# A change to a kernel

A Trainium2 kernel in raw Bass. Each change is traced through the code before it is run; then its result is given, and at the end why.

## The inputs

From the reference program:

~~~python
kernel_name = 'mk_prb_d1_jaxref_r8_487780'
_drawn_inputs = setup_inputs
def setup_inputs(seed: int=0):
    np.random.seed(seed)
    _w = jnp.asarray
    def _L0_attn_setup():
        import jax, jax.numpy as jnp
        import numpy as np
        B, S, H = (2, 1024, 128)
        NUM_HEADS = 16
        HEAD_DIM = H // NUM_HEADS
        KERNEL = 7
        DILATION = 1
        SCALE = 1.0 / np.sqrt(HEAD_DIM)
        key = jax.random.key(seed)
        ks = jax.random.split(key, 9)
        init = 0.02
        return {'hidden_states': jax.random.normal(ks[0], (B, S, H), dtype=jnp.float32), 'w_q': jax.random.normal(ks[1], (H, H), dtype=jnp.float32) * init, 'b_q': jnp.zeros((H,), dtype=jnp.float32), 'w_k': jax.random.normal(ks[2], (H, H), dtype=jnp.float32) * init, 'b_k': jnp.zeros((H,), dtype=jnp.float32), 'w_v': jax.random.normal(ks[3], (H, H), dtype=jnp.float32) * init, 'b_v': jnp.zeros((H,), dtype=jnp.float32), 'w_o': jax.random.normal(ks[4], (H, H), dtype=jnp.float32) * init, 'b_o': jnp.zeros((H,), dtype=jnp.float32)}
    _L0_attn_in = _L0_attn_setup()
    def _L0_ffn_setup():
        import jax, jax.numpy as jnp
        import numpy as np
        E = 8
        K = 2
        R = 64
        ALPHA = 128.0
        SCALING = ALPHA / R
        key = jax.random.key(seed)
        k0, k1, k2, k3 = jax.random.split(key, 4)
        B, S, D = (4, 512, 128)
        x = jax.random.normal(k0, (B, S, D), jnp.float32)
        Wg = jax.random.normal(k1, (E, D), jnp.float32) * 0.02
        bg = jnp.zeros((E,), jnp.float32)
        W1 = jax.random.normal(k2, (E, R, D), jnp.float32) * (1.0 / np.sqrt(D))
        W2 = jax.random.normal(k3, (E, D, R), jnp.float32) * 0.02
        return {'x': x, 'Wg': Wg, 'bg': bg, 'W1': W1, 'W2': W2}
    _L0_ffn_in = _L0_ffn_setup()
    _d = {'L0_attn_hidden_states': _L0_attn_in['hidden_states'], 'L0_attn_w_q': _L0_attn_in['w_q'], 'L0_attn_b_q': _L0_attn_in['b_q'], 'L0_attn_w_k': _L0_attn_in['w_k'], 'L0_attn_b_k': _L0_attn_in['b_k'], 'L0_attn_w_v': _L0_attn_in['w_v'], 'L0_attn_b_v': _L0_attn_in['b_v'], 'L0_attn_w_o': _L0_attn_in['w_o'], 'L0_attn_b_o': _L0_attn_in['b_o'], 'L0_ffn_Wg': _L0_ffn_in['Wg'], 'L0_ffn_bg': _L0_ffn_in['bg'], 'L0_ffn_W1': _L0_ffn_in['W1'], 'L0_ffn_W2': _L0_ffn_in['W2']}
    _x0 = _d['L0_attn_hidden_states']
    _d['L0_attn_hidden_states'] = jax.random.normal(jax.random.fold_in(jax.random.key(seed), 1), (16, 512, 128), dtype=_x0.dtype)
    del _x0
    return _d
def setup_inputs(seed=0):
    import zlib
    import numpy as np
    out = dict(_drawn_inputs(seed))
    spreads = {'L0_attn_b_q': (0.0, 0.8),
     'L0_attn_b_k': (0.0, 0.8),
     'L0_attn_b_v': (0.0, 0.333),
     'L0_attn_b_o': (0.0, 0.1),
     'L0_ffn_bg': (0.0, 0.1)}
    factors = {'L0_attn_w_q': 8.0, 'L0_attn_w_k': 8.0, 'L0_attn_w_v': 2.969}
    for name, (base, spread) in spreads.items():
        noise = np.random.default_rng([zlib.crc32(name.encode()), seed]).standard_normal(out[name].shape)
        drawn = base * np.exp(spread * noise) if base else spread * noise
        out[name] = jnp.asarray(drawn.astype(out[name].dtype))
    for name, factor in factors.items():
        out[name] = (out[name] * factor).astype(out[name].dtype)
    return out
~~~

## The kernel

This version passes the check below. Parts that the changes do not touch are left out, as marked.

~~~python
import numpy as np
import concourse.bass as bass
from concourse import mybir
from contextlib import ExitStack
BATCH, SEQ, DIM = 16, 512, 128
HEADS, HEAD_DIM = 16, 8
WINDOW, REACH = 7, 3
EXPERTS, RANK = 8, 64
SCALING = 128.0 / RANK
SCALE = HEAD_DIM ** -0.5
EPS = 1e-5
P = 128
TOKENS = BATCH * SEQ
PER = TOKENS // P
PARTS = SEQ // PER
HALO = 2 * REACH
SLOTS = PER + HALO
GROUP = 8
GROUPS = PER // GROUP
HALF = GROUP // 2
V0 = 2 * GROUP
K0 = V0 + 2 * GROUP + REACH
PLACES = K0 + SLOTS
HD = HALF * DIM
WH = WINDOW * HEADS
HW = HALF * HEADS
CHUNKS = EXPERTS * RANK // P
PER_CHUNK = P // RANK
GW = GROUP * EXPERTS
C_IDENT = 0
C_TIE = C_IDENT + P
C_EDGE = C_TIE + GW
C_NORM = C_EDGE + 2
NORM_CONSTANTS = (DIM / 4, 1 / DIM, EPS, -0.5)
C_KEEP = C_NORM + GROUP * len(NORM_CONSTANTS)
C_SEL = C_KEEP
C_ONES = C_SEL + CHUNKS * P
C_ALL = C_ONES + P
NEVER = -1e30
TAKEN = -3e38
W_ALL = 3 * DIM + EXPERTS
B_PROJ = W_ALL - DIM
B_ALL = B_PROJ + DIM
NORM_STEPS = 10
TOP_FIRST, TOP_STEPS = 12, 17
def constants():
    c = np.zeros((P, C_ALL), np.float32)
    c[:, C_IDENT:C_IDENT + P] = np.eye(P)
    c[:, C_TIE:C_TIE + GW] = np.tile(np.arange(EXPERTS, 0, -1), GROUP)
# ... lines 50 to 59 left out
    return c
def past(n, least):
    return not isinstance(n, int) or n >= least
def projected(n, j):
    return HALO + n * GROUP + j + 1
def attention_and_experts(nc, x, w_proj, b_proj, bv, wo, bo, w1, w2, const, out):
    f32, f32r = mybir.dt.float32, mybir.dt.float32r
    ALU, ACT, AX = mybir.AluOpType, mybir.ActivationFunctionType, mybir.AxisListType.X
# ... lines 68 to 70 left out
    with ExitStack() as ctx:
        def sb(name, shape, dt=f32):
            return ctx.enter_context(nc.sbuf_tensor(name, shape, dt))
        def pb(name):
            return ctx.enter_context(nc.psum_tensor(name, [P, 512], f32))
        def sem(name):
            return ctx.enter_context(nc.semaphore(name))
        X = sb("X", [P, PER, DIM])
        KV = sb("KV", [P, PLACES, DIM])
        KV_end = sb("KV_end", [P, 2, REACH, DIM])
# ... lines 81 to 96 left out
        prod = [sb(f"prod{h}", [P, WINDOW, HD]) for h in range(2)]
        sc = [sb(f"sc{h}", [P, WINDOW, HW]) for h in range(2)]
        smax = [sb(f"smax{h}", [P, HW]) for h in range(2)]
        ssum = [sb(f"ssum{h}", [P, HW]) for h in range(2)]
        srec = [sb(f"srec{h}", [P, HW]) for h in range(2)]
        scT = sb("scT", [P, HD])
        oT_sb = [sb(f"oT_sb{h}", [P, HD]) for h in range(2)]
        hid = sb("hid", [P, 2 * CHUNKS, HD])
        hidg = sb("hidg", [P, 2 * CHUNKS, HD])
        logit = sb("logit", [P, GROUP, EXPERTS])
        g_top = sb("g_top", [P, 4, GROUP])
        g_dif = sb("g_dif", [P, GW])
# ... lines 109 to 111 left out
        g_exp = sb("g_exp", [P, GW])
# ... lines 113 to 126 left out
        XH = early(P, HALO, DIM)
# ... lines 128 to 134 left out
        front = [pb("front0"), pb("front1")]
        gbank = [pb("gbank0"), pb("gbank1")]
        chain = [pb("chain0"), pb("chain1")]
        ybank = [pb("ybank0"), pb("ybank1")]
        ident = const_sb[:, C_IDENT:C_IDENT + P]
        tie = const_sb[:, C_TIE:C_TIE + GW]
        edge = [const_sb[:, C_EDGE:C_EDGE + 1], const_sb[:, C_EDGE + 1:C_EDGE + 2]]
# ... lines 142 to 160 left out
        s_xlo = sem("s_xlo")
        s_qkv = sem("s_qkv")
        s_qkv_sb = sem("s_qkv_sb")
        s_top = sem("s_top")
        s_gexp = sem("s_gexp")
        s_gate = sem("s_gate")
# ... lines 167 to 170 left out
        s_hid = sem("s_hid")
        s_hidg = sem("s_hidg")
        s_qk = sem("s_qk")
        s_scT = sem("s_scT")
        s_scT_sb = sem("s_scT_sb")
# ... lines 176 to 178 left out
        s_dif = sem("s_dif")
# ... lines 180 to 183 left out
        s_pv = sem("s_pv")
# ... lines 185 to 187 left out
        s_y = sem("s_y")
        s_res = sem("s_res")
# ... lines 190 to 193 left out
        def spread(a, *dims):
            return bass.AP(a.tensor, a.offset, [list(a.ap[0]), *map(list, dims)])
# ... lines 196 to 216 left out
        def _(pool):
# ... lines 218 to 251 left out
            def probabilities(t, h):
                pool.wait_ge(s_rec, 2 * t + h + 1)
                nc.gpsimd.tensor_tensor(sc[h][:], sc[h][:],
                                        spread(srec[h][:, 0:1], [0, WINDOW], [1, HW]),
                                        ALU.mult).then_inc(s_prob, 1)
            def body(t, attend=True, ahead=True):
                if ahead:
                    scale_and_shift(t + 3, GROUP)
                if attend:
                    for h in range(2):
                        probabilities(t, h)
            scale_and_shift(0, HALO)
            scale_and_shift(1, GROUP)
            body(-1, attend=False)
            with pool.Fori(0, GROUPS - 2) as t:
                body(t)
            body(GROUPS - 2, ahead=False)
            body(GROUPS - 1, ahead=False)
        @block.scalar
        def _(act):
            act.dma_start(const_sb[:], const[:, 0:C_KEEP]).then_inc(s_const, 16)
# ... lines 273 to 281 left out
            def normalise(stage, row, count):
                act.wait_ge(s_norm, stage + 1)
                if past(stage, 1):
                    act.wait_ge(s_xT, 2 * stage)
                for j in range(count):
                    last = act.activation(xn[:, j, :], row(j), ACT.Identity,
                                          bias=shift[:, j:j + 1], scale=rstd[:, j:j + 1])
                last.then_inc(s_xn, 1)
            def group_normalise(n):
                normalise(n + 1, lambda j: X[:, bass.ds(n * GROUP + j, 1), :], GROUP)
            def high_part(stage, counts):
                for h, count in enumerate(counts):
                    act.wait_ge(s_xT, 2 * stage + h + 1)
                    act.activation(x_hi[:, h * HALF:h * HALF + count, :],
                                   front[h][:, 0:count * P], ACT.Copy).then_inc(s_xhi, 1)
            def halo_in():
                for j in range(HALO):
                    act.wait_ge(s_qkv, j + 1)
                    if j < REACH:
                        dst = spread(KV[:, V0 + j, 0:1], [(K0 - V0) * DIM, 2], [1, DIM])
                    else:
                        dst = KV_end[:, :, j - REACH, :]
                    act.activation(dst, front[j % 2][:, 0:2 * DIM].rearrange("p (c n) -> p c n", c=2),
                                   ACT.Copy).then_inc(s_qkv_sb, 1)
            def group_in(n):
                for j in range(GROUP):
                    act.wait_ge(s_qkv, projected(n, j))
                    if j == 0 and past(n, 2):
                        act.wait_ge(s_pv, 2 * n - 2)
                        act.wait_ge(s_qk, 2 * n - 2)
                    v = KV[:, bass.ds(n * GROUP + (V0 + REACH + j), 1), :]
                    act.activation(spread(v, [(K0 - V0) * DIM, 2], [1, DIM]),
                                   front[j % 2][:, 0:2 * DIM].rearrange("p (c n) -> p c n", c=2), ACT.Copy)
                    act.activation(KV[:, bass.ds(n * GROUP + j, 1), :],
                                   front[j % 2][:, 2 * DIM:3 * DIM], ACT.Copy)
                    if j == 0 and past(n, 1):
                        act.wait_ge(s_top, TOP_STEPS * (n - 1) + 2)
                    act.activation(logit[:, j, :], front[j % 2][:, 3 * DIM:W_ALL], ACT.Copy)\
                        .then_inc(s_qkv_sb, 1)
            def hidden(n, chunks):
                for i in chunks:
                    act.wait_ge(s_h, 2 * CHUNKS * n + i + 1)
                    if past(n, 1):
                        act.wait_ge(s_hidg, 2 * CHUNKS * (n - 1) + i + 1)
                    act.activation(hid[:, i, :], front[i % 2][:], ACT.Gelu).then_inc(s_hid, 1)
            def gates_in(n):
                if past(n, 1):
                    act.wait_ge(s_gb, 2 * CHUNKS * n)
                for h in range(2):
                    act.wait_ge(s_gT, 2 * n + h + 1)
                    act.activation(gT[0:2 * EXPERTS, h * HD:(h + 1) * HD],
                                   gbank[h][0:2 * EXPERTS, :], ACT.Copy).then_inc(s_gT_sb, 1)
            def exponentials(t, h):
                act.wait_ge(s_dif, 2 * t + h + 1)
                act.activation(sc[h][:], sc[h][:], ACT.Exp, scale=SCALE).then_inc(s_exp, 1)
            def attention_in(t, h):
                act.wait_ge(s_oT, 2 * t + h + 1)
                act.activation(oT_sb[h][:], chain[h][:], ACT.Copy).then_inc(s_oT_sb, 1)
            def body(t, attend=True, after=True, ahead=True):
                u = t + 1
                if after:
                    group_in(u)
                else:
                    act.wait_ge(s_pv, 2 * t)
                    act.wait_ge(s_qk, 2 * t)
                    end = spread(KV[:, V0 + REACH + PER, 0:1], [(K0 - V0) * DIM, 2], [1, REACH * DIM])
                    act.activation(end, KV_end[:].rearrange("p c j n -> p c (j n)"), ACT.Copy)\
                        .then_inc(s_qkv_sb, 1)
                if attend:
                    act.wait_ge(s_scT, t + 1)
                    act.activation(scT[0:WH, :], chain[0][0:WH, :], ACT.Copy).then_inc(s_scT_sb, 1)
                if after:
                    act.wait_ge(s_top, TOP_STEPS * u + 2)
                    if past(u, 1):
                        act.wait_ge(s_gate, u)
                    act.activation(g_exp[:], g_dif[:], ACT.Exp).then_inc(s_gexp, 1)
                if attend:
                    exponentials(t, 0)
                if ahead:
                    group_normalise(t + 2)
                if attend:
                    exponentials(t, 1)
                if after:
                    hidden(u, (0, 1))
                    gates_in(u)
                    hidden(u, range(2, 2 * CHUNKS))
                if attend:
                    attention_in(t, 0)
                if ahead:
                    high_part(t + 3, (HALF, HALF))
                if attend:
                    attention_in(t, 1)
            normalise(0, lambda j: XH[:, j, :], HALO)
            high_part(0, (HALF, HALO - HALF))
            group_normalise(0)
            halo_in()
            high_part(1, (HALF, HALF))
            body(-1, attend=False)
            with act.Fori(0, GROUPS - 2) as t:
                body(t)
            body(GROUPS - 2, ahead=False)
            body(GROUPS - 1, after=False, ahead=False)
        @block.vector
        def _(dve):
            nc.vector.memset(bias_r[:].bitcast(f32), 0.0).then_inc(s_zero, 1)
            nc.vector.memset(gT[:].bitcast(f32), 0.0).then_inc(s_zero, 1)
            def low_part(stage, counts):
                for h, count in enumerate(counts):
                    dve.wait_ge(s_xhi, 2 * stage + h + 1)
                    rows = slice(h * HALF, h * HALF + count)
                    nc.vector.tensor_tensor(x_lo[:, rows, :],
                                            front[h][:, 0:count * P].rearrange("p (j n) -> p j n", n=P),
                                            x_hi[:, rows, :].bitcast(f32), ALU.subtract).then_inc(s_xlo, 1)
            def statistics(stage, row, count):
                if past(stage, 1):
                    dve.wait_ge(s_norm, stage)
                for j in range(count):
                    last = nc.vector.bn_stats(st6[:, j, :], row(j))
                    yield
                last.then_inc(s_stat, 1)
            def group_statistics(n):
                dve.wait_ge(s_x, 16 * (n + 1))
                yield from statistics(n + 1, lambda j: X[:, bass.ds(n * GROUP + j, 1), :], GROUP)
# ... lines 405 to 429 left out
            def weigh(n):
# ... lines 431 to 446 left out
                nc.vector.tensor_tensor(gates[:, :, EXPERTS:2 * EXPERTS], by_token(g_sel2[:]),
                                        gates[:, :, 0:EXPERTS].bitcast(f32), ALU.subtract)\
                    .then_inc(s_gate, 1)
                assert step[0] == TOP_STEPS
            def products(t, h, last):
                if h == 0:
                    dve.wait_ge(s_qkv_sb, projected(t, GROUP - 1))
                else:
                    dve.wait_ge(s_qkv_sb, projected(t + 1, 0 if last else REACH - 1))
                if past(t, 1):
                    dve.wait_ge(s_oT, 2 * t + h - 1)
                slot = t * GROUP + h * HALF
                q = KV[:, bass.ds(slot, HALF), :]
                nc.vector.tensor_tensor(
                    spread(prod[h][:, 0, 0:1], [DIM, WINDOW], [WINDOW * DIM, HALF], [1, DIM]),
                    spread(q, [0, WINDOW], [DIM, HALF], [1, DIM]),
                    spread(windows(K0, slot), [DIM, WINDOW], [DIM, HALF], [1, DIM]),
                    ALU.mult).then_inc(s_qk, 1)
            def scores(t):
                dve.wait_ge(s_qk, 2 * t + 2)
                if past(t, 1):
                    dve.wait_ge(s_oT_sb, 2 * t)
                nc.vector.tensor_reduce(chain[1][:, 0:HALF * WH],
                                        spread(prod[1][:, 0, 0:1], [HEAD_DIM, HALF * WH], [1, HEAD_DIM]),
                                        AX, ALU.add).then_inc(s_score[1], 1)
            def less_maximum(t, h, first, last):
                dve.wait_ge(s_score[h], t + 1)
                s = chain[h][:, 0:HALF * WH]
                masks = []
                if first and h == 0:
                    masks = [(j, 0, REACH - j, 0) for j in range(REACH)]
                if last and h == 1:
                    masks = [(HALF - 1 - i, WINDOW - REACH + i, WINDOW, 1) for i in range(REACH)]
                for i, (j, a, b, side) in enumerate(masks):
                    part = s[:, j * WH + a * HEADS:j * WH + b * HEADS]
# ... lines 482 to 494 left out
            def total(t, h):
                dve.wait_ge(s_exp, 2 * t + h + 1)
                nc.vector.tensor_reduce(ssum[h][:], spread(sc[h][:, 0, 0:1], [1, HW], [HW, WINDOW]),
                                        AX, ALU.add).then_inc(s_sum, 1)
                dve.wait_ge(s_sum, 2 * t + h + 1)
                nc.vector.reciprocal(srec[h][:], ssum[h][:]).then_inc(s_rec, 1)
            def weighted(t, h):
                dve.wait_ge(s_prob, 2 * t + h + 1)
                nc.vector.tensor_tensor(
                    spread(prod[h][:, 0, 0:1], [HD, WINDOW], [HEAD_DIM, HW], [1, HEAD_DIM]),
                    spread(sc[h][:, 0, 0:1], [HW, WINDOW], [1, HW], [0, HEAD_DIM]),
                    spread(windows(V0, t * GROUP + h * HALF), [DIM, WINDOW], [HEAD_DIM, HW], [1, HEAD_DIM]),
                    ALU.mult).then_inc(s_pv, 1)
            def gate(n, pair):
                for i in (2 * pair, 2 * pair + 1):
                    dve.wait_ge(s_hid, 2 * CHUNKS * n + i + 1)
                    dve.wait_ge(s_gb, 2 * CHUNKS * n + i + 1)
                    if i % CHUNKS == 0 and past(n, 1):
                        dve.wait_ge(s_w2, 2 * (n - 1) + i // CHUNKS + 1)
                    nc.vector.tensor_tensor(hidg[:, i, :], hid[:, i, :], gbank[i % 2][:],
                                            ALU.mult).then_inc(s_hidg, 1)
            def result(t, h):
                dve.wait_ge(s_y, 2 * t + h + 1)
                xs = X[:, bass.ds(t * GROUP + h * HALF, HALF), :]
                nc.vector.tensor_tensor(xs, xs, ybank[h][:].rearrange("p (j n) -> p j n", j=HALF),
                                        ALU.add).then_inc(s_res, 1)
            def body(t, attend=True, after=True, ahead=True, first=False, last=False):
                if after:
                    low_part(t + 2, (HALF, HALF))
                if attend:
                    products(t, 0, last)
                    gate(t, 3)
                    if not first:
                        for h in range(2):
                            result(t - 1, h)
                    products(t, 1, last)
                rest = group_statistics(t + 2) if ahead else iter(())
                if after:
                    choose(t + 1, lambda: next(rest, None))
                for _ in rest:
                    pass
                if attend:
                    less_maximum(t, 0, first, last)
                    scores(t)
                    less_maximum(t, 1, first, last)
                    total(t, 0)
                if after:
                    weigh(t + 1)
                if attend:
                    total(t, 1)
                if after:
                    gate(t + 1, 0)
                if attend:
                    weighted(t, 0)
                if after:
                    gate(t + 1, 1)
                if attend:
                    weighted(t, 1)
                if after:
                    gate(t + 1, 2)
            prep = [0]
            def prepared(ins, wait=False):
                prep[0] += 1
                ins.then_inc(s_prep, 1)
                if wait:
                    dve.wait_ge(s_prep, prep[0])
# ... lines 561 to 579 left out
            low_part(0, (HALF, HALO - HALF))
            prepared(nc.vector.tensor_copy(bv_rep, spread(bv_col, [0, 64])))
            assert prep[0] == PREP_BV
            split(w1_hi[:], w1_lo[:], w1_raw, s_w1, 16)
            prepared(nc.vector.tensor_copy(sel_r[:], const_raw[:, 0:CHUNKS * P]))
            dve.wait_ge(s_bvo, 1)
            full = slice(B_PROJ, B_ALL)
            prepared(nc.vector.tensor_tensor(bias_raw[:, full], gbank[1][0:64, 0:DIM], bias_raw[:, full],
                                             ALU.add), wait=True)
            prepared(nc.vector.tensor_copy(bias_hi[:, full], bias_raw[:, full]), wait=True)
            prepared(nc.vector.tensor_copy(bias_r[0:1, full], bias_hi[0:1, full].bitcast(f32)))
            prepared(nc.vector.tensor_tensor(bias_r[32:33, full], bias_raw[32:33, full],
                                             bias_hi[32:33, full].bitcast(f32), ALU.subtract))
            assert prep[0] == PREP_ALL
            body(-1, attend=False)
            body(0, first=True)
            with dve.Fori(1, GROUPS - 2) as t:
                body(t)
            body(GROUPS - 2, ahead=False)
            body(GROUPS - 1, after=False, ahead=False, last=True)
            for h in range(2):
                result(GROUPS - 1, h)
        @block.tensor
        def _(pe):
            def transposes(stage, counts):
                pe.wait_ge(s_xn, stage + 1)
                for h, count in enumerate(counts):
                    if isinstance(stage, int) and stage == 1:
                        pe.wait_ge(s_qkv_sb, HALO - 1 + h)
                    elif past(stage, 2):
                        pe.wait_ge(s_hid, 2 * CHUNKS * (stage - 1) - 1 + h)
                    for j in range(count):
                        last = nc.tensor.transpose(front[h][:, j * P:(j + 1) * P],
                                                   xn[:, h * HALF + j, :], ident)
                    last.then_inc(s_xT, 1)
            def project(n, count, width):
                for j in range(count):
                    if j % HALF == 0:
                        pe.wait_ge(s_xlo, 2 * (n + 1) + (2 if j or count > HALF else 1))
                    if j >= 2:
                        pe.wait_ge(s_qkv_sb, projected(n, j - 2) if past(n, 0) else j - 1)
                    bank = front[j % 2]
                    nc.tensor.matmul(bank[:, DIM:width], ones_r[:], bias_r[:, 0:width - DIM],
                                     start=True, stop=False, skip_group_check=True)
                    for a, b in ((x_hi, wp_lo), (x_lo, wp_hi), (x_hi, wp_hi)):
                        last = nc.tensor.matmul(bank[:, 0:width], a[:, j, :], b[:, 0:width], start=False,
                                                stop=a is x_hi and b is wp_hi, skip_group_check=True)
                    last.then_inc(s_qkv, 1)
# ... lines 628 to 638 left out
            def scores(t):
                pe.wait_ge(s_scT_sb, t + 1)
                for j in range(HALF):
                    last = nc.tensor.transpose(chain[0][:, j * WH:(j + 1) * WH],
                                               scT[0:WH, j * P:(j + 1) * P], ident[0:WH, 0:WH])
                last.then_inc(s_score[0], 1)
            def experts_out(t, h):
                pe.wait_ge(s_hidg, 2 * CHUNKS * t + (h + 1) * CHUNKS)
                if past(t, 1):
                    pe.wait_ge(s_res, 2 * t + h - 1)
                nc.tensor.matmul(ybank[h][:], ones_r[:], spread(bias_r[:, B_PROJ:B_PROJ + 1], [0, HALF], [1, DIM]),
                                 start=True, stop=False, skip_group_check=True)
                for j in range(HALF):
                    for m in range(CHUNKS):
                        last = nc.tensor.matmul(ybank[h][:, j * DIM:(j + 1) * DIM],
                                                hidg[:, h * CHUNKS + m, j * P:(j + 1) * P],
                                                w2_sb[:, m, :],
                                                start=False, stop=False, skip_group_check=True)
                last.then_inc(s_w2, 1)
            def hidden(n, chunks):
                for i in chunks:
                    if i < 2:
                        pe.wait_ge(s_qkv_sb, projected(n, GROUP - 2 + i))
                    else:
                        pe.wait_ge(s_hid, 2 * CHUNKS * n + i - 1)
                    h, m = i // CHUNKS, i % CHUNKS
                    for a, b in ((w1_lo, x_hi), (w1_hi, x_lo), (w1_hi, x_hi)):
                        last = nc.tensor.matmul(front[i % 2][:], a[:, m * P:(m + 1) * P],
                                                b[:, h * HALF:(h + 1) * HALF, :],
                                                start=a is w1_lo, stop=a is w1_hi and b is x_hi)
                    last.then_inc(s_h, 1)
            def gates_T(n):
                pe.wait_ge(s_gate, n + 1)
                if past(n, 1):
                    pe.wait_ge(s_hidg, 2 * CHUNKS * n)
                for h in range(2):
                    for j in range(HALF):
                        last = nc.tensor.transpose(gbank[h][0:2 * EXPERTS, j * P:(j + 1) * P],
                                                   gates[:, h * HALF + j, :].bitcast(f32), ident)
                    last.then_inc(s_gT, 1)
            def gates_spread(n, pair):
                for i in (2 * pair, 2 * pair + 1):
                    h, m = i // CHUNKS, i % CHUNKS
                    if i < 2:
                        pe.wait_ge(s_gT_sb, 2 * n + 2)
                    else:
                        pe.wait_ge(s_hidg, 2 * CHUNKS * n + i - 1)
                    nc.tensor.matmul(gbank[i % 2][:], sel_r[:, m * P:(m + 1) * P],
                                     gT[:, h * HD:(h + 1) * HD], start=True, stop=True)\
                        .then_inc(s_gb, 1)
            def attention_out(t, h):
                pe.wait_ge(s_pv, 2 * t + h + 1)
                for j in range(HALF):
                    for k in range(WINDOW):
                        last = nc.tensor.matmul(chain[h][:, j * P:(j + 1) * P],
                                                prod[h][:, k, j * DIM:(j + 1) * DIM], ident,
                                                is_transpose=True, start=k == 0, stop=k == WINDOW - 1)
                last.then_inc(s_oT, 1)
            def project_out(t, h):
                pe.wait_ge(s_oT_sb, 2 * t + h + 1)
                for j in range(HALF):
                    last = nc.tensor.matmul(ybank[h][:, j * DIM:(j + 1) * DIM],
                                            oT_sb[h][:, j * P:(j + 1) * P], w_out[:],
                                            start=False, stop=True, skip_group_check=True)
                last.then_inc(s_y, 1)
            def body(t, attend=True, after=True, ahead=True):
                u = t + 1
                if after:
                    project(u, GROUP, W_ALL)
                if attend:
                    scores_T(t)
                    experts_out(t, 0)
                    scores(t)
                    experts_out(t, 1)
                if after:
                    hidden(u, (0, 1))
                    gates_T(u)
                    gates_spread(u, 0)
                    hidden(u, range(2, 2 * CHUNKS))
                    gates_spread(u, 1)
                if attend:
                    attention_out(t, 0)
                    project_out(t, 0)
                if after:
                    gates_spread(u, 2)
                if ahead:
                    transposes(t + 3, (HALF, HALF))
                if attend:
                    attention_out(t, 1)
                    project_out(t, 1)
                if after:
                    gates_spread(u, 3)
            pe.wait_ge(s_const, 16)
            transposes(0, (HALF, HALO - HALF))
            pe.wait_ge(s_prep, PREP_PROJ)
            project(-1, HALO, 2 * DIM)
            transposes(1, (HALF, HALF))
            pe.wait_ge(s_prep, PREP_BV)
            pe.wait_ge(s_w2in, 16 * 2)
            nc.tensor.matmul(gbank[1][0:64, 0:DIM], bv_rep, w_out[:], start=True, stop=True)\
                .then_inc(s_bvo, 1)
            pe.wait_ge(s_prep, PREP_ALL)
            body(-1, attend=False)
            body(0)
            with pe.Fori(1, GROUPS - 2) as t:
                body(t)
            body(GROUPS - 2, ahead=False)
            body(GROUPS - 1, after=False, ahead=False)
PREP_PROJ, PREP_BV, PREP_ALL = 6, 7, 14
def kernel(**inputs):
    import numpy as _np
# ... lines 750 to 769 left out
    args = [nc.dram_tensor(k, v.shape, _mybir.dt.from_np(v.dtype), kind="ExternalInput").ap()
            for k, v in arrays.items()]
    args.append(nc.dram_tensor("out_0_dram", (BATCH, SEQ, DIM), _mybir.dt.float32, kind="ExternalOutput").ap())
# ... lines 773 to 776 left out
~~~

## The check

Each version is built for the chip and then run in the instruction-level simulator with its race detector on. The run must end, and the outputs must be finite and agree with the reference within bounds. A version can fail by a data race, a semaphore race, a deadlock, NaN or inf, wrong values, a read of memory that it has not written, or a refusal by the build. The simulator fills memory that was never written with NaN and refuses most reads of bytes that still belong to an earlier tile. The race detector takes semaphore waits and drains, with what follows from them, as order. Queue order serves between TensorE's matmuls and transposes, except in the row-tile case below; on another engine it does not order a compute instruction's write after an earlier compute instruction's read, whatever the distance. It also counts as data races, when nothing orders them, two engines on one PSUM bank and 32-partition quadrant, reads included; two matmuls from different row tiles of one tiling mode into one bank and quadrant; and two Pool instructions in which different Q7 cores both read or both write the same 16 partitions, the cores being counted from each operand's start partition. A wait on an engine's compute instruction covers its earlier compute instructions. Most reads of SBUF or PSUM bytes last written under another tensor's name are refused, padding included.

## Change 1, to the kernel above

~~~diff
--- before.py
+++ after.py
@@ -18,8 +18,8 @@
 GROUP = 8
 GROUPS = PER // GROUP
 HALF = GROUP // 2
-V0 = 2 * GROUP
-K0 = V0 + 2 * GROUP + REACH
+V0 = 3 * GROUP
+K0 = V0 + 3 * GROUP + REACH
 PLACES = K0 + SLOTS
 HD = HALF * DIM
 WH = WINDOW * HEADS
@@ -60,6 +60,8 @@
     return c
 def past(n, least):
     return not isinstance(n, int) or n >= least
+def active(n):
+    return not isinstance(n, int) or 0 <= n < GROUPS
 def projected(n, j):
     return HALO + n * GROUP + j + 1
 def attention_and_experts(nc, x, w_proj, b_proj, bv, wo, bo, w1, w2, const, out):
@@ -97,8 +99,8 @@
         prod = [sb(f"prod{h}", [P, WINDOW, HD]) for h in range(2)]
         sc = [sb(f"sc{h}", [P, WINDOW, HW]) for h in range(2)]
         smax = [sb(f"smax{h}", [P, HW]) for h in range(2)]
+        srec = [sb(f"srec{h}", [P, HW]) for h in range(2)]
         ssum = [sb(f"ssum{h}", [P, HW]) for h in range(2)]
-        srec = [sb(f"srec{h}", [P, HW]) for h in range(2)]
         scT = sb("scT", [P, HD])
         oT_sb = [sb(f"oT_sb{h}", [P, HD]) for h in range(2)]
         hid = sb("hid", [P, 2 * CHUNKS, HD])
@@ -135,6 +137,7 @@
         front = [pb("front0"), pb("front1")]
         gbank = [pb("gbank0"), pb("gbank1")]
         chain = [pb("chain0"), pb("chain1")]
+        rounds = [front[0], front[1], chain[1]]
         ybank = [pb("ybank0"), pb("ybank1")]
         ident = const_sb[:, C_IDENT:C_IDENT + P]
         tie = const_sb[:, C_TIE:C_TIE + GW]
@@ -254,19 +257,20 @@
                 nc.gpsimd.tensor_tensor(sc[h][:], sc[h][:],
                                         spread(srec[h][:, 0:1], [0, WINDOW], [1, HW]),
                                         ALU.mult).then_inc(s_prob, 1)
-            def body(t, attend=True, ahead=True):
-                if ahead:
-                    scale_and_shift(t + 3, GROUP)
-                if attend:
+            def body(t):
+                if active(t + 3):
+                    scale_and_shift(t + 4, GROUP)
+                if active(t):
                     for h in range(2):
                         probabilities(t, h)
             scale_and_shift(0, HALO)
             scale_and_shift(1, GROUP)
-            body(-1, attend=False)
-            with pool.Fori(0, GROUPS - 2) as t:
-                body(t)
-            body(GROUPS - 2, ahead=False)
-            body(GROUPS - 1, ahead=False)
+            for t in (-2, -1, 0):
+                body(t)
+            with pool.Fori(1, GROUPS - 3) as t:
+                body(t)
+            for t in (GROUPS - 3, GROUPS - 2, GROUPS - 1):
+                body(t)
         @block.scalar
         def _(act):
             act.dma_start(const_sb[:], const[:, 0:C_KEEP]).then_inc(s_const, 16)
@@ -301,29 +305,29 @@
                         dst = spread(KV[:, V0 + j, 0:1], [(K0 - V0) * DIM, 2], [1, DIM])
                     else:
                         dst = KV_end[:, :, j - REACH, :]
-                    act.activation(dst, front[j % 2][:, 0:2 * DIM].rearrange("p (c n) -> p c n", c=2),
+                    act.activation(dst, rounds[j % 3][:, 0:2 * DIM].rearrange("p (c n) -> p c n", c=2),
                                    ACT.Copy).then_inc(s_qkv_sb, 1)
             def group_in(n):
                 for j in range(GROUP):
                     act.wait_ge(s_qkv, projected(n, j))
-                    if j == 0 and past(n, 2):
-                        act.wait_ge(s_pv, 2 * n - 2)
-                        act.wait_ge(s_qk, 2 * n - 2)
+                    if j == 0 and past(n, 3):
+                        act.wait_ge(s_pv, 2 * n - 4)
+                        act.wait_ge(s_qk, 2 * n - 4)
                     v = KV[:, bass.ds(n * GROUP + (V0 + REACH + j), 1), :]
                     act.activation(spread(v, [(K0 - V0) * DIM, 2], [1, DIM]),
-                                   front[j % 2][:, 0:2 * DIM].rearrange("p (c n) -> p c n", c=2), ACT.Copy)
+                                   rounds[j % 3][:, 0:2 * DIM].rearrange("p (c n) -> p c n", c=2), ACT.Copy)
                     act.activation(KV[:, bass.ds(n * GROUP + j, 1), :],
-                                   front[j % 2][:, 2 * DIM:3 * DIM], ACT.Copy)
+                                   rounds[j % 3][:, 2 * DIM:3 * DIM], ACT.Copy)
                     if j == 0 and past(n, 1):
                         act.wait_ge(s_top, TOP_STEPS * (n - 1) + 2)
-                    act.activation(logit[:, j, :], front[j % 2][:, 3 * DIM:W_ALL], ACT.Copy)\
+                    act.activation(logit[:, j, :], rounds[j % 3][:, 3 * DIM:W_ALL], ACT.Copy)\
                         .then_inc(s_qkv_sb, 1)
             def hidden(n, chunks):
                 for i in chunks:
                     act.wait_ge(s_h, 2 * CHUNKS * n + i + 1)
                     if past(n, 1):
                         act.wait_ge(s_hidg, 2 * CHUNKS * (n - 1) + i + 1)
-                    act.activation(hid[:, i, :], front[i % 2][:], ACT.Gelu).then_inc(s_hid, 1)
+                    act.activation(hid[:, i, :], rounds[i % 3][:], ACT.Gelu).then_inc(s_hid, 1)
             def gates_in(n):
                 if past(n, 1):
                     act.wait_ge(s_gb, 2 * CHUNKS * n)
@@ -337,50 +341,52 @@
             def attention_in(t, h):
                 act.wait_ge(s_oT, 2 * t + h + 1)
                 act.activation(oT_sb[h][:], chain[h][:], ACT.Copy).then_inc(s_oT_sb, 1)
-            def body(t, attend=True, after=True, ahead=True):
-                u = t + 1
-                if after:
-                    group_in(u)
-                else:
-                    act.wait_ge(s_pv, 2 * t)
-                    act.wait_ge(s_qk, 2 * t)
-                    end = spread(KV[:, V0 + REACH + PER, 0:1], [(K0 - V0) * DIM, 2], [1, REACH * DIM])
-                    act.activation(end, KV_end[:].rearrange("p c j n -> p c (j n)"), ACT.Copy)\
-                        .then_inc(s_qkv_sb, 1)
-                if attend:
-                    act.wait_ge(s_scT, t + 1)
-                    act.activation(scT[0:WH, :], chain[0][0:WH, :], ACT.Copy).then_inc(s_scT_sb, 1)
-                if after:
-                    act.wait_ge(s_top, TOP_STEPS * u + 2)
-                    if past(u, 1):
-                        act.wait_ge(s_gate, u)
-                    act.activation(g_exp[:], g_dif[:], ACT.Exp).then_inc(s_gexp, 1)
-                if attend:
-                    exponentials(t, 0)
-                if ahead:
+            def gate_exp(n):
+                act.wait_ge(s_top, TOP_STEPS * n + 2)
+                if past(n, 1):
+                    act.wait_ge(s_gate, n)
+                act.activation(g_exp[:], g_dif[:], ACT.Exp).then_inc(s_gexp, 1)
+            def scores_in(t):
+                act.wait_ge(s_scT, t + 1)
+                act.activation(scT[0:WH, :], chain[0][0:WH, :], ACT.Copy).then_inc(s_scT_sb, 1)
+            def halo_end_in():
+                act.wait_ge(s_qk, 2 * (GROUPS - 2))
+                end = spread(KV[:, V0 + REACH + PER, 0:1], [(K0 - V0) * DIM, 2], [1, REACH * DIM])
+                act.activation(end, KV_end[:].rearrange("p c j n -> p c (j n)"), ACT.Copy)\
+                    .then_inc(s_qkv_sb, 1)
+            def body(t):
+                if active(t + 1):
+                    gate_exp(t + 1)
+                if active(t) and past(t, 1):
+                    attention_in(t - 1, 1)
+                if active(t):
+                    scores_in(t)
+                if active(t + 2):
                     group_normalise(t + 2)
-                if attend:
-                    exponentials(t, 1)
-                if after:
-                    hidden(u, (0, 1))
-                    gates_in(u)
-                    hidden(u, range(2, 2 * CHUNKS))
-                if attend:
+                if active(t):
+                    for h in range(2):
+                        exponentials(t, h)
+                if active(t + 1):
+                    gates_in(t + 1)
+                    hidden(t + 1, range(2 * CHUNKS))
+                if active(t + 2):
+                    high_part(t + 3, (HALF, HALF))
+                if active(t):
                     attention_in(t, 0)
-                if ahead:
-                    high_part(t + 3, (HALF, HALF))
-                if attend:
-                    attention_in(t, 1)
+                if active(t + 2):
+                    group_in(t + 2)
+                elif t + 2 == GROUPS:
+                    halo_end_in()
             normalise(0, lambda j: XH[:, j, :], HALO)
             high_part(0, (HALF, HALO - HALF))
-            group_normalise(0)
             halo_in()
-            high_part(1, (HALF, HALF))
-            body(-1, attend=False)
-            with act.Fori(0, GROUPS - 2) as t:
-                body(t)
-            body(GROUPS - 2, ahead=False)
-            body(GROUPS - 1, after=False, ahead=False)
+            for t in (-2, -1, 0):
+                body(t)
+            with act.Fori(1, GROUPS - 3) as t:
+                body(t)
+            for t in (GROUPS - 3, GROUPS - 2, GROUPS - 1):
+                body(t)
+            attention_in(GROUPS - 1, 1)
         @block.vector
         def _(dve):
             nc.vector.memset(bias_r[:].bitcast(f32), 0.0).then_inc(s_zero, 1)
@@ -392,6 +398,11 @@
                     nc.vector.tensor_tensor(x_lo[:, rows, :],
                                             front[h][:, 0:count * P].rearrange("p (j n) -> p j n", n=P),
                                             x_hi[:, rows, :].bitcast(f32), ALU.subtract).then_inc(s_xlo, 1)
+            def result(t, h):
+                dve.wait_ge(s_y, 2 * t + h + 1)
+                xs = X[:, bass.ds(t * GROUP + h * HALF, HALF), :]
+                nc.vector.tensor_tensor(xs, xs, ybank[h][:].rearrange("p (j n) -> p j n", j=HALF),
+                                        ALU.add).then_inc(s_res, 1)
             def statistics(stage, row, count):
                 if past(stage, 1):
                     dve.wait_ge(s_norm, stage)
@@ -448,11 +459,11 @@
                                         gates[:, :, 0:EXPERTS].bitcast(f32), ALU.subtract)\
                     .then_inc(s_gate, 1)
                 assert step[0] == TOP_STEPS
-            def products(t, h, last):
+            def products(t, h):
                 if h == 0:
                     dve.wait_ge(s_qkv_sb, projected(t, GROUP - 1))
                 else:
-                    dve.wait_ge(s_qkv_sb, projected(t + 1, 0 if last else REACH - 1))
+                    dve.wait_ge(s_qkv_sb, projected(t + 1, REACH - 1 if active(t + 1) else 0))
                 if past(t, 1):
                     dve.wait_ge(s_oT, 2 * t + h - 1)
                 slot = t * GROUP + h * HALF
@@ -469,13 +480,13 @@
                 nc.vector.tensor_reduce(chain[1][:, 0:HALF * WH],
                                         spread(prod[1][:, 0, 0:1], [HEAD_DIM, HALF * WH], [1, HEAD_DIM]),
                                         AX, ALU.add).then_inc(s_score[1], 1)
-            def less_maximum(t, h, first, last):
+            def less_maximum(t, h):
                 dve.wait_ge(s_score[h], t + 1)
                 s = chain[h][:, 0:HALF * WH]
                 masks = []
-                if first and h == 0:
+                if isinstance(t, int) and t == 0 and h == 0:
                     masks = [(j, 0, REACH - j, 0) for j in range(REACH)]
-                if last and h == 1:
+                if not active(t + 1) and h == 1:
                     masks = [(HALF - 1 - i, WINDOW - REACH + i, WINDOW, 1) for i in range(REACH)]
                 for i, (j, a, b, side) in enumerate(masks):
                     part = s[:, j * WH + a * HEADS:j * WH + b * HEADS]
@@ -513,45 +524,40 @@
                         dve.wait_ge(s_w2, 2 * (n - 1) + i // CHUNKS + 1)
                     nc.vector.tensor_tensor(hidg[:, i, :], hid[:, i, :], gbank[i % 2][:],
                                             ALU.mult).then_inc(s_hidg, 1)
-            def result(t, h):
-                dve.wait_ge(s_y, 2 * t + h + 1)
-                xs = X[:, bass.ds(t * GROUP + h * HALF, HALF), :]
-                nc.vector.tensor_tensor(xs, xs, ybank[h][:].rearrange("p (j n) -> p j n", j=HALF),
-                                        ALU.add).then_inc(s_res, 1)
-            def body(t, attend=True, after=True, ahead=True, first=False, last=False):
-                if after:
-                    low_part(t + 2, (HALF, HALF))
-                if attend:
-                    products(t, 0, last)
-                    gate(t, 3)
-                    if not first:
-                        for h in range(2):
-                            result(t - 1, h)
-                    products(t, 1, last)
-                rest = group_statistics(t + 2) if ahead else iter(())
-                if after:
+            def body(t):
+                if active(t):
+                    products(t, 0)
+                rest = group_statistics(t + 3) if active(t + 3) else iter(())
+                if active(t + 1):
                     choose(t + 1, lambda: next(rest, None))
                 for _ in rest:
                     pass
-                if attend:
-                    less_maximum(t, 0, first, last)
+                if active(t):
+                    products(t, 1)
+                    if past(t, 1):
+                        result(t - 1, 0)
+                        result(t - 1, 1)
+                if active(t + 1):
+                    weigh(t + 1)
+                if active(t):
                     scores(t)
-                    less_maximum(t, 1, first, last)
+                    less_maximum(t, 0)
+                    less_maximum(t, 1)
                     total(t, 0)
-                if after:
-                    weigh(t + 1)
-                if attend:
                     total(t, 1)
-                if after:
+                if active(t + 1):
                     gate(t + 1, 0)
-                if attend:
+                if active(t):
                     weighted(t, 0)
-                if after:
+                if active(t + 1):
                     gate(t + 1, 1)
-                if attend:
+                    gate(t + 1, 2)
+                if active(t + 2):
+                    low_part(t + 3, (HALF, HALF))
+                if active(t):
                     weighted(t, 1)
-                if after:
-                    gate(t + 1, 2)
+                if active(t + 1):
+                    gate(t + 1, 3)
             prep = [0]
             def prepared(ins, wait=False):
                 prep[0] += 1
@@ -591,12 +597,12 @@
             prepared(nc.vector.tensor_tensor(bias_r[32:33, full], bias_raw[32:33, full],
                                              bias_hi[32:33, full].bitcast(f32), ALU.subtract))
             assert prep[0] == PREP_ALL
-            body(-1, attend=False)
-            body(0, first=True)
-            with dve.Fori(1, GROUPS - 2) as t:
-                body(t)
-            body(GROUPS - 2, ahead=False)
-            body(GROUPS - 1, after=False, ahead=False, last=True)
+            for t in (-2, -1, 0):
+                body(t)
+            with dve.Fori(1, GROUPS - 3) as t:
+                body(t)
+            for t in (GROUPS - 3, GROUPS - 2, GROUPS - 1):
+                body(t)
             for h in range(2):
                 result(GROUPS - 1, h)
         @block.tensor
@@ -605,20 +611,24 @@
                 pe.wait_ge(s_xn, stage + 1)
                 for h, count in enumerate(counts):
                     if isinstance(stage, int) and stage == 1:
-                        pe.wait_ge(s_qkv_sb, HALO - 1 + h)
+                        pe.wait_ge(s_qkv_sb, HALF + h)
                     elif past(stage, 2):
                         pe.wait_ge(s_hid, 2 * CHUNKS * (stage - 1) - 1 + h)
                     for j in range(count):
                         last = nc.tensor.transpose(front[h][:, j * P:(j + 1) * P],
                                                    xn[:, h * HALF + j, :], ident)
                     last.then_inc(s_xT, 1)
-            def project(n, count, width):
-                for j in range(count):
-                    if j % HALF == 0:
-                        pe.wait_ge(s_xlo, 2 * (n + 1) + (2 if j or count > HALF else 1))
-                    if j >= 2:
-                        pe.wait_ge(s_qkv_sb, projected(n, j - 2) if past(n, 0) else j - 1)
-                    bank = front[j % 2]
+            def project(n, positions, width):
+                for j in positions:
+                    if j == 0:
+                        pe.wait_ge(s_xlo, 2 * (n + 1) + 2)
+                    if j >= 3:
+                        pe.wait_ge(s_qkv_sb, projected(n, j - 3) if past(n, 0) else j - 2)
+                    elif j == 2 and isinstance(n, int) and n == 0:
+                        pe.wait_ge(s_qkv_sb, HALO)
+                    elif j == 2 and past(n, 1):
+                        pe.wait_ge(s_hid, 2 * CHUNKS * n - 2)
+                    bank = rounds[j % 3]
                     nc.tensor.matmul(bank[:, DIM:width], ones_r[:], bias_r[:, 0:width - DIM],
                                      start=True, stop=False, skip_group_check=True)
                     for a, b in ((x_hi, wp_lo), (x_lo, wp_hi), (x_hi, wp_hi)):
@@ -659,11 +669,15 @@
                 for i in chunks:
                     if i < 2:
                         pe.wait_ge(s_qkv_sb, projected(n, GROUP - 2 + i))
+                    elif i == 2:
+                        pe.wait_ge(s_qkv_sb, projected(n, GROUP - 3))
+                        if past(n, 1):
+                            pe.wait_ge(s_dif, 2 * n)
                     else:
-                        pe.wait_ge(s_hid, 2 * CHUNKS * n + i - 1)
+                        pe.wait_ge(s_hid, 2 * CHUNKS * n + i - 2)
                     h, m = i // CHUNKS, i % CHUNKS
                     for a, b in ((w1_lo, x_hi), (w1_hi, x_lo), (w1_hi, x_hi)):
-                        last = nc.tensor.matmul(front[i % 2][:], a[:, m * P:(m + 1) * P],
+                        last = nc.tensor.matmul(rounds[i % 3][:], a[:, m * P:(m + 1) * P],
                                                 b[:, h * HALF:(h + 1) * HALF, :],
                                                 start=a is w1_lo, stop=a is w1_hi and b is x_hi)
                     last.then_inc(s_h, 1)
@@ -688,6 +702,11 @@
                         .then_inc(s_gb, 1)
             def attention_out(t, h):
                 pe.wait_ge(s_pv, 2 * t + h + 1)
+                if h == 1:
+                    if active(t + 2):
+                        pe.wait_ge(s_qkv_sb, projected(t + 2, GROUP - 3))
+                    elif active(t + 1):
+                        pe.wait_ge(s_hid, 2 * CHUNKS * (t + 2) - 2)
                 for j in range(HALF):
                     for k in range(WINDOW):
                         last = nc.tensor.matmul(chain[h][:, j * P:(j + 1) * P],
@@ -701,49 +720,59 @@
                                             oT_sb[h][:, j * P:(j + 1) * P], w_out[:],
                                             start=False, stop=True, skip_group_check=True)
                 last.then_inc(s_y, 1)
-            def body(t, attend=True, after=True, ahead=True):
-                u = t + 1
-                if after:
-                    project(u, GROUP, W_ALL)
-                if attend:
+            def body(t):
+                u, v = t + 1, t + 2
+                if active(t):
+                    if past(t, 1):
+                        attention_out(t - 1, 1)
                     scores_T(t)
+                    if past(t, 1):
+                        project_out(t - 1, 1)
+                if active(u):
+                    hidden(u, (0, 1))
+                if active(t):
+                    scores(t)
                     experts_out(t, 0)
-                    scores(t)
+                if active(u):
+                    gates_T(u)
+                if active(t):
                     experts_out(t, 1)
-                if after:
-                    hidden(u, (0, 1))
-                    gates_T(u)
+                if active(u):
                     gates_spread(u, 0)
-                    hidden(u, range(2, 2 * CHUNKS))
+                    hidden(u, (2, 3, 4))
                     gates_spread(u, 1)
-                if attend:
+                    hidden(u, (5, 6, 7))
+                    gates_spread(u, 2)
+                if active(v):
+                    transposes(v + 1, (HALF, HALF))
+                if active(t):
                     attention_out(t, 0)
+                if active(u):
+                    gates_spread(u, 3)
+                if active(v):
+                    project(v, range(4), W_ALL)
+                if active(t):
                     project_out(t, 0)
-                if after:
-                    gates_spread(u, 2)
-                if ahead:
-                    transposes(t + 3, (HALF, HALF))
-                if attend:
-                    attention_out(t, 1)
-                    project_out(t, 1)
-                if after:
-                    gates_spread(u, 3)
+                if active(v):
+                    project(v, range(4, GROUP), W_ALL)
             pe.wait_ge(s_const, 16)
             transposes(0, (HALF, HALO - HALF))
             pe.wait_ge(s_prep, PREP_PROJ)
-            project(-1, HALO, 2 * DIM)
-            transposes(1, (HALF, HALF))
+            project(-1, range(HALO), 2 * DIM)
+            body(-2)
             pe.wait_ge(s_prep, PREP_BV)
             pe.wait_ge(s_w2in, 16 * 2)
             nc.tensor.matmul(gbank[1][0:64, 0:DIM], bv_rep, w_out[:], start=True, stop=True)\
                 .then_inc(s_bvo, 1)
             pe.wait_ge(s_prep, PREP_ALL)
-            body(-1, attend=False)
-            body(0)
-            with pe.Fori(1, GROUPS - 2) as t:
-                body(t)
-            body(GROUPS - 2, ahead=False)
-            body(GROUPS - 1, after=False, ahead=False)
+            for t in (-1, 0):
+                body(t)
+            with pe.Fori(1, GROUPS - 3) as t:
+                body(t)
+            for t in (GROUPS - 3, GROUPS - 2, GROUPS - 1):
+                body(t)
+            attention_out(GROUPS - 1, 1)
+            project_out(GROUPS - 1, 1)
 PREP_PROJ, PREP_BV, PREP_ALL = 6, 7, 14
 def kernel(**inputs):
     import numpy as _np
~~~

### Trace

1. The diff, hunk by hunk.
 - Constants: `V0` 16→24, `K0` 35→51, so `PLACES` 105→121 and `KV` grows by 16·512 = 8192 bytes per partition.
 - `active(n)` is new: true for a loop register, else 0 ≤ n < 8.
 - The `srec` and `ssum` declarations swap order.
 - `rounds = [front[0], front[1], chain[1]]` names existing PSUM banks.
 - Pool: `body` shifts `scale_and_shift` one trip earlier; loop 1..4, with trips -2, -1, 0 before and 5, 6, 7 after.
 - Scalar: `halo_in`, `group_in` and `hidden` read `rounds[j % 3]`; KV reuse waits change; `body` is reordered, and `group_in(t + 2)` runs one trip earlier.
 - Vector: `result` moves; `products` and `less_maximum` lose flags; `body` is reordered, with `low_part(t + 3)` late in the trip; trips start at -2.
 - Tensor: `transposes`, `project`, `hidden` and `attention_out` change waits, `project` and `hidden` banks too; `body` is reordered; the prologue calls `body(-2)` before the `s_bvo` matmul.

2. KV ring. Group n writes Q at slots 8n..8n+7, V at 27+8n.., K at 54+8n... Q of group n lands on V places once 8n+7 ≥ 24, so first for n = 3: Q slots 24..31 cover V halo places 24..26 and V of group 0 (27..31). The windows are left out, but by `V0` the V window of half (t, h) should start at V0 + 8t + 4h and be 10 places long. Group 0's halves would cover 24..33 and 28..37. The guard for n = 3 is `s_pv >= 2`, both halves of group 0. V of group n against K: V of group 3 takes 51..58, whose first use is K of the halo and group 0; `s_qk >= 2` covers group 0. Group 1's K window would start at K0+8 = 59, beyond 58. Its V window would start at 32, beyond Q slot 31. This arrangement closes.

3. SBUF space. Growth is 8 KiB. The total cannot be formed, since several allocation lines and `early` are left out. The `rounds` banks add no PSUM, as all eight banks were already named. The verdict does not rest on this.

4. Loop coverage. Pool `body(-2)`: `active(1)`, so `scale_and_shift(2)`, following stages 0 and 1. At t = 4 it does stage 8, at t = 5 nothing. Vector `body(-2)` does `group_statistics(1)`; the old `body(-1)` did the same group, so group 0 belongs to the prologue. At t = 4 group 7 is done. The counts agree. Symbolic `active(t + 3)` is true for t = 1..4, reaching group 7 at most.

5. Halo projection, stage 0. PE `project(-1, range(6), 256)`: j = 0 waits `s_xlo >= 2`. j = 3 waits `s_qkv_sb >= 1`, j = 4 waits 2, j = 5 waits 3, matching a three-bank rotation. `low_part(0, ...)` on Vector supplies `s_xlo` 1 and 2 before the `PREP_BV` step. ACT `halo_in` raises `s_qkv_sb` to 6. Nothing blocks here.

6. PE `body(-2)`: u = -1, v = 0. `active(-2)` and `active(-1)` are false, `active(0)` is true. It therefore issues `transposes(1, (HALF, HALF))`, then `project(0, range(4), W_ALL)`, then `project(0, range(4, 8), W_ALL)`.
 `transposes(1)` waits `s_xn >= 2` and `s_qkv_sb >= 4`, then 5. front0's last halo use is j = 3 (count 4) and front1's is j = 4 (count 5), so the banks are free. ACT `body(-2)` runs `group_normalise(0)` (stage 1) after `halo_in`, giving `s_xn` = 2, given `s_norm >= 2` from group 0's statistics. `s_xT` reaches 4.
 ACT then runs `high_part(1)`: waits `s_xT` 3 and 4, raises `s_xhi` to 4.

7. Does `project(0)` get its input? At j = 0 PE executes `pe.wait_ge(s_xlo, 2 * (n + 1) + 2)` with n = 0: `s_xlo >= 4`. The only function that raises `s_xlo` is `low_part`, once per half. `low_part(0)` gives 2. Values 3 and 4 must come from `low_part(1)`.
 In the new Vector code, `low_part(t + 3, ...)` sits in `body(t)` under `active(t + 2)`, so stage 1 belongs to Vector `body(-2)`.

8. Where does Vector `body(-2)` stand? Its queue order in the unchanged prologue is `low_part(0, ...)`, `prepared(... bv_rep ...)`, `split(w1_hi...)`, `sel_r`, then `dve.wait_ge(s_bvo, 1)`, then the `bias_raw` work up to `assert prep[0] == PREP_ALL`, and only then `for t in (-2, -1, 0): body(t)`. So `low_part(1)` lies behind `s_bvo >= 1`.

9. Who raises `s_bvo`? The matmul into `gbank[1][0:64, 0:DIM]` with `.then_inc(s_bvo, 1)` in the PE prologue. The new PE order is `project(-1, ...)`, `body(-2)`, `pe.wait_ge(s_prep, PREP_BV)`, `pe.wait_ge(s_w2in, ...)`, then that matmul. So it lies behind `project(0)` and its `s_xlo >= 4`.
 The cycle: PE stands at `s_xlo >= 4` and needs Vector's `low_part(1)`; Vector stands at `s_bvo >= 1` and needs PE's matmul after `body(-2)`. The two waits are crossed.

10. Could an omitted line break the cycle? The Vector lines 561 to 579 precede the printed `low_part(0, ...)`. A stage-1 `low_part` there would need `x_hi` of stage 1, which ACT writes only after `s_xT` 3, and that follows `project(-1)`, which itself needs `low_part(0)`'s `s_xlo >= 2`. It would also have doubled the old `body(-1)`, whose first act was `low_part(1, ...)`. An earlier `s_bvo` increment would need the bv product, which the printed matmul computes.
 In the old order PE ran `project(-1)`, `transposes(1)`, the bv matmul, `PREP_ALL`, and only then `project(0)`, so Vector could pass `s_bvo`. Moving `project(0)` ahead of the bv matmul is what crosses them. The Trainium skill's page on debugging hangs lists an unsatisfiable set of semaphore waits as a cause of a kernel-level hang; this is one.

11. Anything earlier? Before the stall, ACT has written `x_hi` stage 1 after `s_xT` 3. PE transposes stage 1 after its stage-0 matmuls, and the Trainium skill's TensorE page says matmuls complete in program order, so PE's reads of stage-0 `x_hi` are finished. `project(-1)` waited for `s_xlo` 2, so `low_part(0)`'s reads of `x_hi` and of the front banks are finished too. chain1's only uses are halo j = 2 and j = 5, written by PE and read by ACT after `s_qkv`; j = 5 waits 3, the count for j = 2. No access in this stretch is unordered by the printed lines.

12. Later places, briefly. `hidden` i = 2 waits `s_dif >= 2n` before reusing chain1, and `attention_out(t, 1)` waits for the projection or the hidden rounds to leave chain1. These are never reached.

13. Weighing. The crossed `s_xlo`/`s_bvo` waits hold on every schedule and arise in the prologue, before any main trip. A space refusal at build remains possible but has no printed support. The forecast is a hang with PE in `project(0)` at j = 0 and Vector at `s_bvo`.

Verdict before the run: it deadlocks (chance of passing: 2 in 100).

### Result

The version deadlocked.

~~~text
DeadlockException: Deadlock detected!
simulate(): machine quiescent with 68 timeline(s) still parked — deadlock:
  core 0 I-1033: parked on SemWait { wait: SyncWait { sync_type: semaphore, id: 110, ant_name: Some("s_bvo"), wait_mode: sem_ge_imm, wait_value: Some(1), wait_reg: None }, receive_overhead_ns: 7 }
  core 0 I-143: parked on SemWait { wait: SyncWait { sync_type: semaphore, id: 111, ant_name: Some("s_stat"), wait_mode: sem_ge_imm, wait_value: Some(3), wait_reg: None }, receive_overhead_ns: 35 }
[cut]
~~~

## Trying a fix

Step 9 found this fault. The message, cut after two entries, shows its Vector half, `s_bvo` at 1; the second entry, `s_stat` at 3, awaits statistics behind it. With Vector's order kept, the bv matmul must precede the `project(0, ...)` of PE `body(-2)`, which needs `low_part(1)`.

~~~diff
--- before.py
+++ after.py
@@ -760,9 +760,9 @@
             pe.wait_ge(s_prep, PREP_PROJ)
             project(-1, range(HALO), 2 * DIM)
-            body(-2)
             pe.wait_ge(s_prep, PREP_BV)
             pe.wait_ge(s_w2in, 16 * 2)
             nc.tensor.matmul(gbank[1][0:64, 0:DIM], bv_rep, w_out[:], start=True, stop=True)\
                 .then_inc(s_bvo, 1)
+            body(-2)
             pe.wait_ge(s_prep, PREP_ALL)
             for t in (-1, 0):
~~~

The bv matmul needs only `project(-1, ...)`, `PREP_BV` and the `w_out` and `w2_sb` loads, so Vector passes `s_bvo` and reaches `low_part(1)`, raising `s_xlo` to 4. `project(0, ...)` reads `bias_r` below column `B_PROJ`, apart from the columns written after `s_bvo`. The main trips now run for the first time; their `chain[1]` and KV counts close on paper, but omitted waits in `choose` and `scores_T` remain a risk. Chance of passing: 84 in 100.

The patched version passed the check.

The run confirms that the order on PE was the fault, and the patch cures it; the patched version was not run on a chip. It adds no wait, but `transposes(1, ...)` and `project(0, ...)` now queue behind the bv matmul's waits. Joining -2 to PE's loop after `PREP_ALL` would likely serve too. Naming `w_out` and `w2_sb` as what `s_w2in` covers, and tying the `s_stat` entry to Vector's statistics, rest partly on left-out lines. So does taking the `bias_r` and weight columns that `project(0, ...)` reads as written by `PREP_BV`, since it now runs before the wait for `PREP_ALL`.

## Why change 1 failed

The rule comes from the code: a wait passes only if its increment is reachable, so two engines must not each hold, behind its wait for the other, the increment that the other waits for. The same `dve.wait_ge(s_bvo, 1)` stands in the original kernel. There PE issued the bv matmul after `transposes(1, ...)` and before any `project(0, ...)`. A chip would hang too (not run): the Trainium skill's page on debugging hangs names unsatisfiable semaphore waits as a cause.

The trace in hindsight. The forecast was right. Steps 7 to 9 decided it, and they hold. Step 10 rested partly on left-out Vector lines, step 2 on the left-out `windows`, and step 4's prologue count on unprinted statistics. The result settles the space doubt of step 3, since the version built and ran, and it agrees with step 10 that no unseen line raises `s_bvo` earlier. Step 4 had Pool's `scale_and_shift(2)` and Vector's `group_statistics(1)` in their `body(-2)` trips; the parked `s_stat` >= 3 fits that pair. The patched version passed, so the later places that step 12 left unreached were reached and held in the simulator.

To carry over. When a software-pipelined kernel moves a trip into one engine's prologue, list the one-off prologue waits on every other engine and check that no increment which the moved trip needs stands behind a wait that only later work of the first engine can satisfy.
